# A change to a kernel

A Trainium2 kernel in raw Bass. Each change is traced through the code before it is run; then its result is given, and at the end why.

## The reference

~~~python
import numpy as np
import jax
import jax.numpy as jnp
def _softmax(x, axis=-1):
    return jax.nn.softmax(x, axis=axis)
def _gelu(x):
    return jax.nn.gelu(x, approximate=True)
def _silu(x):
    return jax.nn.silu(x)
def _sigmoid(x):
    return jax.nn.sigmoid(x)
def _layernorm(x, axis=-1, eps=1e-05):
    m = jnp.mean(x, axis=axis, keepdims=True)
    v = jnp.var(x, axis=axis, keepdims=True)
    return (x - m) / jnp.sqrt(v + eps)
def _scatter_add(tgt, idx, src, axis=0):
    return tgt.at[idx].add(src)
def _segment_sum(src, seg, n):
    return jax.ops.segment_sum(src, seg, n)
kernel_name = 'mk_cond_resid_d2_seqx_r4_9cbcfe'
def setup_inputs(seed: int=0):
    np.random.seed(seed)
    _w = jnp.asarray
    def _rec_inputs():
        import jax
        import jax.numpy as jnp
        _rk = jax.random.key(seed)
        x = -0.0003929 + 0.9999 * jax.random.normal(jax.random.fold_in(_rk, 1), (32, 64, 1024), jnp.float32)
        _lenS = 64 - jax.random.randint(jax.random.fold_in(_rk, 7), (32,), 0, max(1, 64 // 4) + 1, jnp.int32)
        _lenS2 = 64 - jax.random.randint(jax.random.fold_in(_rk, 8), (32,), 0, max(1, 64 // 4) + 1, jnp.int32)
        itok_B_78_3631 = jax.random.randint(jax.random.fold_in(_rk, 11), (32,), 78, 908, jnp.int32)
        itok_B_0_23 = jax.random.randint(jax.random.fold_in(_rk, 12), (32,), 0, 24, jnp.int32)
        return (x, itok_B_78_3631, itok_B_0_23)
    x, itok_B_78_3631, itok_B_0_23 = _rec_inputs()
    def _L0_cond_setup():
        import math
        import jax, jax.numpy as jnp
        import numpy as np
        B, H, N, L = (16, 64, 64, 1024)
        DT_MIN, DT_MAX = (0.001, 0.1)
        def _get_kernel(log_dt, C, log_A_real, A_imag, length):
            dt = jnp.exp(log_dt)
            Cc = C[..., 0] + 1j * C[..., 1]
            A = -jnp.exp(log_A_real) + 1j * A_imag
            dtA = A * dt[:, None]
            Ct = Cc * (jnp.exp(dtA) - 1.0) / A
            P = dtA[:, :, None] * jnp.arange(length, dtype=jnp.float32)
            K = 2.0 * jnp.einsum('hn,hnl->hl', Ct, jnp.exp(P)).real
            return K
        key = jax.random.key(seed)
        ks = jax.random.split(key, 5)
        u = jax.random.normal(ks[0], (B, H, L), dtype=jnp.float32)
        log_dt = jax.random.uniform(ks[1], (H,), dtype=jnp.float32) * (math.log(DT_MAX) - math.log(DT_MIN)) + math.log(DT_MIN)
        C = jax.random.normal(ks[2], (H, N, 2), dtype=jnp.float32)
        log_A_real = jnp.log(0.5 * jnp.ones((H, N), dtype=jnp.float32))
        A_imag = math.pi * jnp.broadcast_to(jnp.arange(N, dtype=jnp.float32), (H, N))
        D = jax.random.normal(ks[3], (H,), dtype=jnp.float32)
        length = jax.random.randint(ks[4], (B,), 1, L + 1, dtype=jnp.int32)
        return {'u': u, 'log_dt': log_dt, 'C': C, 'log_A_real': log_A_real, 'A_imag': A_imag, 'D': D, 'length': length}
    _L0_cond_all = _L0_cond_setup()
    _L0_cond_in = {k: v for k, v in _L0_cond_all.items() if k in ('log_dt', 'C', 'log_A_real', 'A_imag', 'D')}
    del _L0_cond_all
    def _L1_cond_setup():
        import jax, jax.numpy as jnp
        import numpy as np
        R = 16
        ALPHA = 32
        SCALING = ALPHA / R
        SLOTS = 32
        IN_F = 1024
        OUT_F = 1024
        B, T = (8, 256)
        key = jax.random.key(seed)
        k1, k2, k3, k4, k5, k6 = jax.random.split(key, 6)
        x = jax.random.normal(k1, (B, T, IN_F), dtype=jnp.float32)
        adapter_mapping = jax.random.randint(k2, (B,), 0, SLOTS, dtype=jnp.int32)
        W = jax.random.normal(k3, (OUT_F, IN_F), dtype=jnp.float32) * 0.02
        b = jax.random.normal(k4, (OUT_F,), dtype=jnp.float32) * 0.02
        lora_As = jax.random.normal(k5, (SLOTS, IN_F, R), dtype=jnp.float32) * 0.02
        lora_Bs = jax.random.normal(k6, (SLOTS, R, OUT_F), dtype=jnp.float32) * 0.02
        return {'x': x, 'adapter_mapping': adapter_mapping, 'W': W, 'b': b, 'lora_As': lora_As, 'lora_Bs': lora_Bs}
    _L1_cond_all = _L1_cond_setup()
    _L1_cond_in = {k: v for k, v in _L1_cond_all.items() if k in ('W', 'b', 'lora_As', 'lora_Bs')}
    del _L1_cond_all
    return {'x': x, 'itok_B_78_3631': itok_B_78_3631, 'itok_B_0_23': itok_B_0_23, 'L0_cond_log_dt': _L0_cond_in['log_dt'], 'L0_cond_C': _L0_cond_in['C'], 'L0_cond_log_A_real': _L0_cond_in['log_A_real'], 'L0_cond_A_imag': _L0_cond_in['A_imag'], 'L0_cond_D': _L0_cond_in['D'], 'L1_cond_W': _L1_cond_in['W'], 'L1_cond_b': _L1_cond_in['b'], 'L1_cond_lora_As': _L1_cond_in['lora_As'], 'L1_cond_lora_Bs': _L1_cond_in['lora_Bs']}
def reference(x, itok_B_78_3631, itok_B_0_23, L0_cond_log_dt, L0_cond_C, L0_cond_log_A_real, L0_cond_A_imag, L0_cond_D, L1_cond_W, L1_cond_b, L1_cond_lora_As, L1_cond_lora_Bs):
    import jax
    import jax.numpy as jnp
    def _L0_cond_ref(u, log_dt, C, log_A_real, A_imag, D, length):
        import math
        import jax, jax.numpy as jnp
        import numpy as np
        B, H, N, L = (16, 64, 64, 1024)
        DT_MIN, DT_MAX = (0.001, 0.1)
        def _get_kernel(log_dt, C, log_A_real, A_imag, length):
            dt = jnp.exp(log_dt)
            Cc = C[..., 0] + 1j * C[..., 1]
            A = -jnp.exp(log_A_real) + 1j * A_imag
            dtA = A * dt[:, None]
            Ct = Cc * (jnp.exp(dtA) - 1.0) / A
            P = dtA[:, :, None] * jnp.arange(length, dtype=jnp.float32)
            K = 2.0 * jnp.einsum('hn,hnl->hl', Ct, jnp.exp(P)).real
            return K
        Bq, Hq, Lq = u.shape
        K = _get_kernel(log_dt, C, log_A_real, A_imag, Lq)
        n = 2 * Lq
        kf = jnp.fft.rfft(K, n=n)
        uf = jnp.fft.rfft(u, n=n)
        y = jnp.fft.irfft(uf * kf[None], n=n)[..., :Lq]
        y = y + u * D[:, None]
        mask = (jnp.arange(Lq)[None, :] < length[:, None]).astype(u.dtype)
        return y * mask[:, None, :]
    def _L1_cond_ref(x, adapter_mapping, W, b, lora_As, lora_Bs):
        import jax, jax.numpy as jnp
        import numpy as np
        R = 16
        ALPHA = 32
        SCALING = ALPHA / R
        SLOTS = 32
        IN_F = 1024
        OUT_F = 1024
        B, T = (8, 256)
        base_out = jnp.einsum('bti,oi->bto', x, W) + b
        A = lora_As[adapter_mapping]
        Bm = lora_Bs[adapter_mapping]
        lora_h = jnp.einsum('bti,bir->btr', x, A)
        lora_out = jnp.einsum('btr,bro->bto', lora_h, Bm)
        return base_out + lora_out * SCALING
    x = x + _L0_cond_ref(x, L0_cond_log_dt, L0_cond_C, L0_cond_log_A_real, L0_cond_A_imag, L0_cond_D, itok_B_78_3631)
    x = x + _L1_cond_ref(x, itok_B_0_23, L1_cond_W, L1_cond_b, L1_cond_lora_As, L1_cond_lora_Bs)
    return x
_drawn_inputs = setup_inputs
def setup_inputs(seed=0):
    import zlib
    import numpy as np
    out = dict(_drawn_inputs(seed))
    spreads = {'L0_cond_log_A_real': (-0.6931471824645996, 0.2)}
    factors = {'L1_cond_b': 5.485}
    for name, (base, spread) in spreads.items():
        noise = np.random.default_rng([zlib.crc32(name.encode()), seed]).standard_normal(out[name].shape)
        drawn = base * np.exp(spread * noise) if base else spread * noise
        out[name] = jnp.asarray(drawn.astype(out[name].dtype))
    for name, factor in factors.items():
        out[name] = (out[name] * factor).astype(out[name].dtype)
    return out
~~~

## The kernel

This version passes the check below. Parts that the changes do not touch are left out, as marked.

~~~python
from contextlib import ExitStack
import concourse.bass as bass
from concourse import mybir
ALU = mybir.AluOpType
ACT = mybir.ActivationFunctionType
AX_X = mybir.AxisListType.X
F32 = mybir.dt.float32
F32R = mybir.dt.float32r
I32 = mybir.dt.int32
P = 128
B, H, L = 32, 64, 1024
N = 64
Q = 128
ND = L // Q
G = 8
NG = H // G
R = 16
SLOTS = 32
NT = B // 2
PI = 3.141592653589793
TWO_PI = 6.2831850
ROUND = 12582912.0
# ... lines 23 to 25 left out
NJ = Q + 1
MA, MB = 8, 16
C_J, C_EYE, C_REV, C_M2, C_OFF, C_OFFX, C_LPOS, C_EXP, C_BM, C_SEL, C_END = (
    0, 129, 257, 385, 449, 450, 451, 459, 483, 611, 613)
def constants():
# ... lines 31 to 50 stand in the diff
            return stack.enter_context(nc.sbuf_tensor(name, shape, dt))
        def sem(name):
# ... lines 53 to 70 stand in the diff
        toep = [sb(f"toep{u}", [P, G, Q], stack=one) for u in range(2)]
# ... lines 72 to 84 stand in the diff
        krow = sb("krow", [G, Q], stack=one)
        zero = hank[0:2 * G, 0, :]
        one.close()
# ... lines 88 to 93 stand in the diff
        h_f32 = sb("h_f32", [2 * R, P], stack=two)
        xs_hi = [sb(f"xs_hi{u}", [P, ND, P], F32R, stack=two) for u in range(2)]
        xs_lo = [sb(f"xs_lo{u}", [P, ND, P], F32R, stack=two) for u in range(2)]
        KB = 3 * 32 + 2
        b_stk = [sb(f"b_stk{u}", [KB, L], F32R, stack=two) for u in range(2)]
# ... lines 99 to 104 stand in the diff
        psV = ctx.enter_context(nc.psum_tensor("psV", [P, 2, 512], F32))
# ... lines 106 to 108 left out
        in_w = sem("in_w")
# ... lines 110 to 120 left out
        turn_ready = sem("turn_ready")
        whole_ready = sem("whole_ready")
        frac_ready = sem("frac_ready")
        sin_ready = sem("sin_ready")
        modes_ready = sem("modes_ready")
        mag_ready = sem("mag_ready")
# ... lines 127 to 133 stand in the diff
        kcol_ready = sem("kcol_ready")
        k_turned = sem("k_turned")
        krow_ready = sem("krow_ready")
        scan_step = sem("scan_step")
        u_copied = sem("u_copied")
# ... lines 139 to 153 stand in the diff
        a_lo_ready = sem("a_lo_ready")
# ... lines 155 to 159 left out
        out_taken = sem("out_taken")
# ... lines 161 to 178 stand in the diff
                sp.wait_ge(k_stored, q * 16 + 16)
                if not first:
                    sp.wait_ge(flipped, q * 2)
                src = bass.AP(tensor=kpad.tensor, offset=u * G * 2 * Q + 1, ap=[[1, P], [2 * Q, G], [1, Q]])
                sp.dma_start(hank[:], src).then_inc(hankel_in, 16)
            sp.dma_start(prm, par).then_inc(in_par, 16)
            sp.dma_start(len_sb[:], lens).then_inc(in_small, 16)
            sp.dma_start(d_sb[:], dvec).then_inc(in_small, 16)
            sp.dma_start(slot_ids[:], slots).then_inc(in_small, 16)
            load_x(0, 0)
            sp.wait_ge(zeros_made, 1)
            sp.dma_start(kpad[:, :, 0:Q].rearrange("u c q -> (u c) q"), zero).then_inc(zeros_stored, 16)
            load_x(1, 1)
            load_w(0)
            sp.wait_ge(zeros_stored, 16)
            hankel(0, 0, first=True)
            def group(g, u, i, more_x=True):
                if more_x:
# ... lines 197 to 225 stand in the diff
                for u in range(2):
# ... lines 227 to 229 left out
            for u in range(2):
                sp.wait_ge(out_stored[u], 16 * (NT // 2 + 1))
        @block.tensor
        def _(pe):
# ... lines 234 to 240 stand in the diff
                        pe.wait_ge(v_ready, half + 1)
                        if half == 0:
# ... lines 243 to 249 stand in the diff
                pe.wait_ge(in_x[u], i * 16 + 16)
                for half in range(2):
# ... lines 252 to 254 left out
                    for k in range(4):
                        c = 4 * half + k
                        mm = pe.matmul(psU[:, c, 0:(ND - 1) * B], vin[:, c, :],
# ... lines 258 to 266 left out
            def flip(q):
                pe.wait_ge(hankel_in, q * 16 + 16)
                for half in range(2):
                    if isinstance(q, int) and q == 0:
                        pe.wait_ge(v_ready, 2 + half + 1)
                    pe.matmul(psV[:, half, :], cst[:, C_REV:C_REV + Q],
                              hank[:, 4 * half:4 * half + 4, :].rearrange("p c j -> p (c j)"),
# ... lines 274 to 288 stand in the diff
            make_v(0)
# ... lines 290 to 306 left out
            def tile(t, u):
# ... lines 308 to 312 left out
                for c in range(ND):
                    for a, v in ((a_hi, xs_hi), (a_lo, xs_hi), (a_hi, xs_lo)):
                        mm = pe.matmul(hp, a[u][:, c, :], v[u][:, c, :],
# ... lines 316 to 331 left out
            with pe.Fori(0, NT // 2) as i:
                for u in range(2):
# ... lines 334 to 354 stand in the diff
                    if not (isinstance(q, int) and q == 0):
                        act.wait_ge(u_ready, q * 2 - 2 + half + 1)
                        act.wait_ge(kcol_ready, q)
                    act.activation(vin[:, 4 * half:4 * half + 4, :].rearrange("p c s -> p (c s)"),
                                   psV[:, half, :], ACT.Copy).then_inc(v_ready, 1)
            def copy_u(q, u):
                for half in range(2):
# ... lines 362 to 364 left out
                    rows = slice(4 * half, 4 * half + 4)
                    act.activation(st[u][:, rows, :, :].rearrange("p c d b -> p c (d b)"),
                                   psU[:, rows, 0:(ND - 1) * B], ACT.Copy).then_inc(u_copied, 1)
            def k_rows(q):
# ... lines 369 to 371 left out
                act.activation(krow[:, 1:Q], psV[0:G, 0, 1:Q], ACT.Copy).then_inc(krow_ready, 1)
                act.activation(krow[:, 0:1], psV[0:G, 0, 0:1], ACT.Identity,
                               bias=d_sb[:, bass.ds(q, 1)]).then_inc(krow_ready, 1)
# ... lines 375 to 408 stand in the diff
            with act.Fori(0, 3) as i:
# ... lines 410 to 433 stand in the diff
                               a_raw[u][:].rearrange("p k (c r) -> p c k r", r=R), ACT.Copy).then_inc(a_hi_ready, 1)
            def take(t, u, i):
                for half in range(2):
                    act.wait_ge(out_ready, t * 2 + 4 + half + 1)
                    if half == 0:
                        act.wait_ge(out_stored[u], i * 16 + 16)
# ... lines 440 to 446 stand in the diff
                for u in range(2):
# ... lines 448 to 456 left out
        def _(dve):
# ... lines 458 to 461 left out
            def mark(ins):
                count[0] += 1
                ins.then_inc(dve_step, 1)
# ... lines 465 to 502 stand in the diff
                dve.wait_ge(u_copied, q * 2 + 2)
                if not (isinstance(q, int) and q == 0):
                    dve.wait_ge(scan_step, base)
                for d in range(1, ND - 1):
                    done = base + 5 * (d - 1)
                    if d > 1:
                        fill()
                        dve.wait_ge(scan_step, done)
                    dve.tensor_tensor(sa[:], s[:, :, d - 1, :], own, ALU.mult).then_inc(scan_step, 1)
                    dve.tensor_tensor(sx[0:N], s[N:P, :, d - 1, :], cross[N:P], ALU.mult).then_inc(scan_step, 1)
                    dve.tensor_tensor(sx[N:P], s[0:N, :, d - 1, :], cross[0:N], ALU.mult).then_inc(scan_step, 1)
                    dve.wait_ge(scan_step, done + 1)
                    dve.tensor_tensor(s[:, :, d, :], s[:, :, d, :], sa[:], ALU.add).then_inc(scan_step, 1)
                    fill()
                    dve.wait_ge(scan_step, done + 4)
                    dve.tensor_tensor(s[:, :, d, :], s[:, :, d, :], sx[:], ALU.add).then_inc(scan_step, 1)
                while fillers:
                    fill()
            dt, ea, decay, theta, tanh, eq = (col(k) for k in range(6))
            are, args = col(6), col(8, 4)
# ... lines 523 to 528 stand in the diff
            dve.wait_ge(in_par, 16)
            step(dve.tensor_scalar(k2, logs, LOG2E, ROUND, ALU.mult, ALU.add))
# ... lines 531 to 540 left out
            dve.scalar_tensor_tensor(decay, ea, -1.0, dt, ALU.mult, ALU.mult).then_inc(rates_ready, 1)
            dve.wait_ge(rates_ready, 2)
            dve.tensor_scalar(freq[:, 0:H], theta, 1.0 / (2 * PI), None, ALU.mult).then_inc(freq_ready, 1)
# ... lines 544 to 550 stand in the diff
            mark(dve.tensor_scalar(args[:, 0:H], f, float(Q), 0.25, ALU.mult, ALU.add))
            mark(dve.tensor_scalar(args[:, H:2 * H], f, float(Q), cst[:, C_OFFX:C_OFFX + 1], ALU.mult, ALU.add))
            step(dve.tensor_copy(args[:, 2 * H:3 * H], f))
            wh = col(12, 3)
# ... lines 555 to 561 stand in the diff
            step(dve.reciprocal(om, om))
# ... lines 563 to 569 left out
            sq, cosm, nr, ni, m1, m2, m3, m4 = (col(k) for k in (20, 21, 12, 13, 14, 15, 17, 18))
# ... lines 571 to 577 left out
            mark(dve.tensor_tensor(m2, ni, wi, ALU.mult))
            mark(dve.tensor_tensor(m3, nr, wi, ALU.mult))
# ... lines 580 to 622 stand in the diff
                                  a_raw[u][:].rearrange("p k (c r) -> p c k r", r=R),
                                  a_hi[u][:].bitcast(F32).rearrange("p c (k r) -> p c k r", k=2),
                                  ALU.subtract).then_inc(a_lo_ready, 1)
            def stack_b(t, u, i):
                dve.wait_ge(in_b[u], i * 32 + 32)
# ... lines 628 to 633 left out
            def stack_h(t, u):
# ... lines 635 to 639 left out
                dve.tensor_tensor(h_stk[u][64:96, :], hp, own, ALU.mult).then_inc(h_step, 1)
# ... lines 641 to 648 stand in the diff
            rows = slice(3 * 32, KB)
            hi = b_stk[0][rows, :]
            step(dve.tensor_copy(hi, bias[rows, :]))
            step(dve.tensor_tensor(bias_t[rows, :], bias[rows, :], hi.bitcast(F32), ALU.subtract))
            step(dve.tensor_scalar(bias[rows, :], hi.bitcast(F32), cst[rows, C_SEL:C_SEL + 1], None, ALU.mult))
            for u in range(2):
# ... lines 655 to 661 stand in the diff
                    stack_h(t, u)
# ... lines 663 to 668 stand in the diff
            stack_b(NT - 1, 1, NT // 2 - 1)
# ... lines 670 to 678 stand in the diff
                else:
                    pool.wait_ge(modes_ready, 1)
                t = modes[:, bass.ds(q * G, G), :]
                pool.tensor_tensor(mag[:, :, 1:NJ].rearrange("p c (m n) -> p c m n", m=MA),
                                   t[:, :, MB:MB + MA].unsqueeze(3).to_broadcast([P, G, MA, MB]),
                                   t[:, :, 0:MB].unsqueeze(2).to_broadcast([P, G, MA, MB]),
                                   ALU.mult).then_inc(mag_ready, 1)
            def rotation(q):
                if not (isinstance(q, int) and q == 0):
                    pool.wait_ge(v_made, q * 2)
                else:
                    pool.wait_ge(coef_ready, 4)
                pool.tensor_tensor(rot[:].rearrange("p c a n -> p (c a) n"),
                                   cst[:, C_M2:C_M2 + N].unsqueeze(1).to_broadcast([P, 2 * G, N]),
                                   coef[:, bass.ds(q * G, G), :].rearrange("p c a -> p (c a)").unsqueeze(2)
# ... lines 694 to 718 stand in the diff
            pool.memset(credit[0:1, 4:5], 0.0).then_inc(out_stored[1], 16)
# ... lines 720 to 722 left out
            for c in range(G):
                ins = pool.tensor_scalar(turn[:, c, :], cst[:, C_J:C_J + NJ], freq[:, c:c + 1],
# ... lines 725 to 733 left out
            pool.tensor_tensor(col(22), col(22), col(23), ALU.add).then_inc(two_c, 1)
# ... lines 735 to 753 stand in the diff
# ... lines 754 to 756 left out
    ld = np.broadcast_to(a["L0_cond_log_dt"][None, :], (P, H))
# ... lines 758 to 763 stand in the diff
        "dvec": np.ascontiguousarray(a["L0_cond_D"].reshape(NG, G).T),
# ... lines 765 to 774 left out
    args = [nc.dram_tensor(n, v.shape, mybir.dt.from_np(v.dtype), kind="ExternalInput").ap()
# ... lines 776 to 780 left out
~~~

## The check

Each version is built for the chip and then run in the instruction-level simulator with its race detector on. The run must end, and the outputs must be finite and agree with the reference within bounds. A version can fail by a data race, a semaphore race, a deadlock, NaN or inf, wrong values, a read of memory that it has not written, or a refusal by the build. The simulator fills memory that was never written with NaN and refuses most reads of bytes that still belong to an earlier tile. The race detector takes semaphore waits and drains, with what follows from them, as order. Queue order serves between TensorE's matmuls and transposes, except in the row-tile case below; on another engine it does not order a compute instruction's write after an earlier compute instruction's read, whatever the distance. It also counts as data races, when nothing orders them, two engines on one PSUM bank and 32-partition quadrant, reads included; two matmuls from different row tiles of one tiling mode into one bank and quadrant; and two Pool instructions in which different Q7 cores both read or both write the same 16 partitions, the cores being counted from each operand's start partition. A wait on an engine's compute instruction covers its earlier compute instructions. Most reads of SBUF or PSUM bytes last written under another tensor's name are refused, padding included.

## Change 1, to the kernel above

~~~diff
--- before.py
+++ after.py
@@ -31,20 +31,20 @@
     import numpy as np
     c = np.zeros((P, C_END), np.float32)
     p = np.arange(P)
-    c[:, C_J:C_J + NJ] = np.arange(NJ)
+    c[:, C_J:C_J + NJ] = Q - np.arange(NJ)
     c[:, C_EYE:C_EYE + P] = np.eye(P)
     c[:, C_REV:C_REV + P] = np.eye(P)[::-1]
     c[:, C_M2:C_M2 + N] = (p[:, None] % N == np.arange(N)[None, :])
     c[:, C_OFF] = np.where(p < N, 0.25, 0.5)
     c[:, C_OFFX] = np.where(p < N, 0.0, 0.5)
     c[:, C_LPOS:C_LPOS + ND] = p[:, None] + Q * np.arange(ND)[None, :]
-    c[:, C_EXP:C_EXP + MB] = 1 + np.arange(MB)
-    c[:, C_EXP + MB:C_EXP + MB + MA] = MB * np.arange(MA)
+    c[:, C_EXP:C_EXP + MB] = MB - np.arange(MB)
+    c[:, C_EXP + MB:C_EXP + MB + MA] = MB * (MA - 1 - np.arange(MA))
     c[:2 * R, C_BM:C_BM + P] = 2.0 * (p[:2 * R, None] // R == np.arange(P)[None, :] // H)
     c[3 * 32, C_SEL] = 1.0
     c[3 * 32 + 1, C_SEL + 1] = 1.0
     return c
-def conv_then_lora(nc, xT, par, dvec, lens, slots, wT, bias2, loraA, loraB, consts, out):
+def conv_then_lora(nc, xT, xB, par, dvec, lens, slots, wT, bias2, loraA, loraB, consts, out):
     kpad = nc.dram_tensor("kpad", [2, G, 2 * Q], F32, kind="Internal").ap()
     with ExitStack() as ctx:
         def sb(name, shape, dt=F32, stack=ctx):
@@ -53,18 +53,21 @@
             return ctx.enter_context(nc.semaphore(name))
         x = sb("x", [P, H, ND * B])
         w_hi = sb("w_hi", [P, ND, L], F32R)
+        before = ExitStack()
+        w_raw = sb("w_raw", [P, ND, L], stack=before)
+        before.close()
         w_lo = sb("w_lo", [P, ND, L], F32R)
         cst = sb("cst", [P, C_END])
         slot_ids = sb("slot_ids", [1, B], I32)
         credit = sb("credit", [1, 8])
+        mask = sb("mask", [P, ND, B])
         one = ExitStack()
-        modes = sb("modes", [P, H, MB + MA], stack=one)
+        modes = sb("modes", [P, H + G, MB + MA], stack=one)
         mag = sb("mag", [P, G, NJ], stack=one)
         turn = sb("turn", [P, G, NJ], stack=one)
         phase = sb("phase", [P, G, NJ], stack=one)
-        w_raw = sb("w_raw", [P, L], stack=one)
-        exps = [sb(f"exps{u}", [P, G, NJ], stack=one) for u in range(2)]
-        exps_rev = sb("exps_rev", [P, G, Q], stack=one)
+        exps = [sb(f"exps{u}", [P, G, Q], stack=one) for u in range(2)]
+        exps_rev = sb("exps_rev", [P, G, NJ], stack=one)
         vin = sb("vin", [P, G, P], stack=one)
         rot = sb("rot", [P, G, 2, N], stack=one)
         hank = sb("hank", [P, G, Q], stack=one)
@@ -72,13 +75,11 @@
         st = [sb(f"st{u}", [P, G, ND - 1, B], stack=one) for u in range(2)]
         sa = sb("sa", [P, G, B], stack=one)
         sx = sb("sx", [P, G, B], stack=one)
-        ym = [sb(f"ym{u}", [P, 2, ND * B], stack=one) for u in range(2)]
         prm = exps[1][:].rearrange("p g j -> p (g j)")[:, 0:5 * H].rearrange("p (k h) -> p k h", k=5)
         freq = sb("freq", [P, H + G], stack=one)
         lam_own = sb("lam_own", [P, H], stack=one)
         lam_cross = sb("lam_cross", [P, H], stack=one)
-        coef = sb("coef", [P, H, 2], stack=one)
-        mask = sb("mask", [P, ND, B], stack=one)
+        coef = sb("coef", [P, H + G, 2], stack=one)
         len_sb = sb("len_sb", [P, B], I32, stack=one)
         d_sb = sb("d_sb", [G, NG], stack=one)
         kcol = sb("kcol", [P, G], stack=one)
@@ -88,6 +89,7 @@
         two = ExitStack()
         a_raw = [sb(f"a_raw{u}", [P, 2, P], stack=two) for u in range(2)]
         b_raw = [sb(f"b_raw{u}", [2 * R, L], stack=two) for u in range(2)]
+        xt = [sb(f"xt{u}", [P, ND, 2, H], stack=two) for u in range(2)]
         a_hi = [sb(f"a_hi{u}", [P, ND, 2 * R], F32R, stack=two) for u in range(2)]
         a_lo = [sb(f"a_lo{u}", [P, ND, 2 * R], F32R, stack=two) for u in range(2)]
         res = [sb(f"res{u}", [P, L], stack=two) for u in range(2)]
@@ -99,6 +101,7 @@
         h_stk = [sb(f"h_stk{u}", [KB, P], F32R, stack=two) for u in range(2)]
         bias = sb("bias", [KB, L], stack=two)
         bias_t = sb("bias_t", [KB, L], stack=two)
+        zt = sb("zt", [P, ND, 2, H], stack=two)
         two.close()
         psU = ctx.enter_context(nc.psum_tensor("psU", [P, G, 256], F32))
         psY = ctx.enter_context(nc.psum_tensor("psY", [P, 2, 512], F32))
@@ -127,7 +130,7 @@
         coef_ready = sem("coef_ready")
         rot_ready = sem("rot_ready")
         exps_ready = sem("exps_ready")
-        rev_ready = sem("rev_ready")
+        fwd_ready = sem("fwd_ready")
         v_made = sem("v_made")
         v_ready = sem("v_ready")
         u_ready = sem("u_ready")
@@ -139,15 +142,17 @@
         pool_step = sem("pool_step")
         two_c = sem("two_c")
         y_ready = sem("y_ready")
-        masked = sem("masked")
-        added = sem("added")
-        last_added = sem("last_added")
+        y_taken = sem("y_taken")
+        mask_ready = sem("mask_ready")
         w_eye = sem("w_eye")
         w_hi_ready = sem("w_hi_ready")
         w_lo_ready = sem("w_lo_ready")
         in_a = [sem(f"in_a{u}") for u in range(2)]
         in_b = [sem(f"in_b{u}") for u in range(2)]
         in_bias = sem("in_bias")
+        in_xt = [sem(f"in_xt{u}") for u in range(2)]
+        z_masked = sem("z_masked")
+        x1_ready = sem("x1_ready")
         xs_hi_ready = sem("xs_hi_ready")
         xs_lo_ready = sem("xs_lo_ready")
         a_hi_ready = sem("a_hi_ready")
@@ -161,18 +166,32 @@
         out_stored = [sem(f"out_stored{u}") for u in range(2)]
         STEPS = 5 * (ND - 2)
         YQ = G // 2
-        A_DRAM = loraA
-        B_DRAM = loraB
-        def wait_x1(eng):
-            eng.wait_ge(added, 2 + (NG - 1) * YQ)
-            eng.wait_ge(last_added, YQ)
+        def wait_layer1(eng):
+            eng.wait_ge(y_taken, 2 + NG * YQ)
+        def phase_free(eng, q):
+            eng.wait_ge(turn_ready, q + 1)
+            if not (isinstance(q, int) and q == 0):
+                eng.wait_ge(exps_ready, q * 2)
+        def fractions(eng, q):
+            eng.tensor_scalar(phase[:], turn[:], ROUND, -ROUND, ALU.add, ALU.add).then_inc(whole_ready, 1)
+            eng.wait_ge(whole_ready, q + 1)
+            eng.tensor_tensor(phase[:], turn[:], phase[:], ALU.subtract).then_inc(frac_ready, 1)
+        def powers(eng, q, half):
+            eng.wait_ge(sin_ready, q + 1)
+            eng.wait_ge(mag_ready, q + 2)
+            if not (isinstance(q, int) and q == 0):
+                eng.wait_ge(v_made, q * 2 - 2 + half + 1)
+                eng.wait_ge(fwd_ready, q * 2 - 2 + half + 1)
+            rows = slice(4 * half, 4 * half + 4)
+            eng.tensor_tensor(exps_rev[:, rows, :], phase[:, rows, :], mag[:, rows, :],
+                              ALU.mult).then_inc(exps_ready, 1)
         block = ctx.enter_context(nc.Block())
         @block.sync
         def _(sp):
             def load_x(g, u):
                 sp.dma_start(x[:, bass.ds(g * G, G), :], xT[:, bass.ds(g * G, G), :]).then_inc(in_x[u], 16)
             def load_w(g):
-                sp.dma_start(w_raw[:], wT[:, bass.ds(g, 1), :].rearrange("p c o -> p (c o)")).then_inc(in_w, 16)
+                sp.dma_start(w_raw[:, bass.ds(g, 1), :], wT[:, bass.ds(g, 1), :]).then_inc(in_w, 16)
             def hankel(q, u, first=False):
                 sp.wait_ge(krow_ready, q * 2 + 2)
                 sp.dma_start(kpad[u, :, Q:2 * Q], krow[:]).then_inc(k_stored, 16)
@@ -197,29 +216,35 @@
                     sp.wait_ge(in_x[u], i * 16 + 16)
                     load_x(g + 2, u)
                 hankel(g + 1, 1 - u)
-                sp.wait_ge(w_lo_ready, g + 1)
+                sp.wait_ge(in_w, g * 16 + 16)
                 load_w(g + 1)
             with sp.Fori(0, 3) as i:
                 for u in range(2):
                     group(i * 2 + u, u, i)
             group(6, 0, 3, more_x=False)
+            def load_xt(t, u):
+                sp.dma_start(xt[u][:].rearrange("p d b h -> p (d b h)"), xB[bass.ds(t * P, P), :]).then_inc(in_xt[u], 16)
             def load_ab(t, u):
                 for k in range(2):
                     s = sp.value_load(slot_ids[0:1, bass.ds(t * 2 + k, 1)], min_val=0, max_val=SLOTS - 1)
                     sp.dma_start(a_raw[u][:, k, :],
-                                 A_DRAM[bass.ds(s, 1)].rearrange("s p f -> (s p) f")).then_inc(in_a[u], 16)
+                                 loraA[bass.ds(s, 1)].rearrange("s p f -> (s p) f")).then_inc(in_a[u], 16)
                     sp.dma_start(b_raw[u][R * k:R * k + R, :],
-                                 B_DRAM[bass.ds(s, 1)].rearrange("s r f -> (s r) f")).then_inc(in_b[u], 16)
-            sp.wait_ge(exps_ready, 2 * NG)
-            load_ab(0, 0)
-            load_ab(1, 1)
-            wait_x1(sp)
+                                 loraB[bass.ds(s, 1)].rearrange("s r f -> (s r) f")).then_inc(in_b[u], 16)
+            sp.wait_ge(mag_ready, NG + 2)
+            sp.wait_ge(sin_ready, NG + 1)
+            for u in range(2):
+                load_xt(u, u)
+                load_ab(u, u)
+            wait_layer1(sp)
             sp.dma_start(bias[3 * 32:KB, :], bias2).then_inc(in_bias, 16)
             def tile(t, u, last=False):
                 if not last:
                     sp.wait_ge(a_lo_ready, t + 1)
                     sp.wait_ge(b_ready, t + 1)
                     load_ab(t + 2, u)
+                    sp.wait_ge(xs_lo_ready, t + 1)
+                    load_xt(t + 2, u)
                 sp.wait_ge(out_taken, t * 2 + 4 + 2)
                 sp.dma_start(out[bass.ds(t * P, P), :], res[u][:]).then_inc(out_stored[u], 16)
             with sp.Fori(0, NT // 2 - 1) as i:
@@ -234,7 +259,7 @@
             def make_v(q):
                 pe.wait_ge(rot_ready, q + 1)
                 for half in range(2):
-                    pe.wait_ge(rev_ready, q * 2 + half + 1)
+                    pe.wait_ge(exps_ready, q * 2 + half + 1)
                     if not isinstance(q, int):
                         pe.wait_ge(toep_ready, q * 2 - 2 + half + 1)
                     elif q == 1:
@@ -243,7 +268,7 @@
                             pe.wait_ge(krow_ready, 2)
                     for k in range(4):
                         c = 4 * half + k
-                        mm = pe.matmul(psV[:, half, k * P:(k + 1) * P], exps_rev[:, c, :],
+                        mm = pe.matmul(psV[:, half, k * P:(k + 1) * P], exps_rev[:, c, 1:NJ],
                                        rot[:, c, :, :].rearrange("p a n -> p (a n)"), start=True, stop=True)
                     mm.then_inc(v_made, 1)
             def inject(q, u, i):
@@ -274,15 +299,17 @@
                               start=True, stop=True).then_inc(flipped, 1)
             def outputs(g, u):
                 pe.wait_ge(toep_ready, g * 2 + 2)
-                pe.wait_ge(scan_step, g * STEPS + STEPS)
+                pe.wait_ge(fwd_ready, g * 2 + 2)
                 for r in range(YQ):
-                    pe.wait_ge(masked, g * YQ + r + 1)
+                    pe.wait_ge(y_taken, g * YQ + r + 1)
                     for k in range(2):
                         c = 2 * r + k
                         pe.matmul(psY[:, r % 2, k * 256:(k + 1) * 256], toep[u][:, c, :],
                                   x[:, bass.ds(g * G + c, 1), :].rearrange("p a f -> p (a f)"),
                                   start=True, stop=False)
-                        mm = pe.matmul(psY[:, r % 2, k * 256 + B:(k + 1) * 256], exps[u][:, c, 1:NJ],
+                        if c == 0:
+                            pe.wait_ge(scan_step, g * STEPS + STEPS)
+                        mm = pe.matmul(psY[:, r % 2, k * 256 + B:(k + 1) * 256], exps[u][:, c, :],
                                        st[u][:, c, :, :].rearrange("p d b -> p (d b)"), start=False, stop=True)
                     mm.then_inc(y_ready, 1)
             pe.wait_ge(in_small, 64)
@@ -334,21 +361,24 @@
                     tile(i * 2 + u, u)
         @block.scalar
         def _(act):
-            def turns(q):
+            def turns(q, part=range(G)):
                 act.wait_ge(frac_ready, q)
-                for c in range(G):
+                for c in part:
                     a = act.activation(turn[:, c, :], cst[:, C_J:C_J + NJ], ACT.Identity,
                                        bias=cst[:, C_OFF:C_OFF + 1], scale=freq[:, bass.ds(q * G + c, 1)])
-                a.then_inc(turn_ready, 1)
+                if c == G - 1:
+                    a.then_inc(turn_ready, 1)
             def sines(q):
                 act.wait_ge(frac_ready, q + 1)
                 act.activation(phase[:], phase[:], ACT.Sin, scale=TWO_PI).then_inc(sin_ready, 1)
-            def reverse(q, u, half):
-                act.wait_ge(exps_ready, q * 2 + half + 1)
-                if not (isinstance(q, int) and q == 0):
-                    act.wait_ge(v_made, q * 2 - 2 + half + 1)
-                rows = slice(4 * half, 4 * half + 4)
-                act.activation(exps_rev[:, rows, :], exps[u][:, rows, Q - 1::-1], ACT.Copy).then_inc(rev_ready, 1)
+            def forward(q, u):
+                for half in range(2):
+                    act.wait_ge(exps_ready, q * 2 + half + 1)
+                    if half == 0 and not isinstance(q, int):
+                        act.wait_ge(y_ready, q * YQ - YQ)
+                    rows = slice(4 * half, 4 * half + 4)
+                    act.activation(exps[u][:, rows, :], exps_rev[:, rows, Q - 1::-1],
+                                   ACT.Copy).then_inc(fwd_ready, 1)
             def copy_v(q):
                 for half in range(2):
                     act.wait_ge(v_made, q * 2 + half + 1)
@@ -375,34 +405,37 @@
             def copy_toep(q, u, half):
                 act.wait_ge(flipped, q * 2 + half + 1)
                 if half == 0 and not (isinstance(q, int) and q < 2):
-                    act.wait_ge(masked, q * YQ - YQ + 2)
+                    act.wait_ge(y_ready, q * YQ - YQ)
                 act.activation(toep[u][:, 4 * half:4 * half + 4, :].rearrange("p c j -> p (c j)"),
                                psV[:, half, :], ACT.Copy).then_inc(toep_ready, 1)
             def split_w(g):
                 act.wait_ge(w_eye, g + 1)
-                act.activation(w_hi[:, bass.ds(g, 1), :].rearrange("p c o -> p (c o)"), w_raw[:],
+                act.activation(w_hi[:, bass.ds(g, 1), :], w_raw[:, bass.ds(g, 1), :],
                                ACT.Copy).then_inc(w_hi_ready, 1)
+            def take_y(g, r):
+                act.wait_ge(y_ready, g * YQ + r + 1)
+                act.activation(x[:, bass.ds(g * G + 2 * r, 2), :],
+                               psY[:, r % 2, :].rearrange("p (a f) -> p a f", a=2), ACT.Copy).then_inc(y_taken, 1)
             act.dma_start(cst[:], consts).then_inc(in_small, 16)
             tmp = st[1][:].rearrange("p g d b -> p (g d b)")
             act.wait_ge(rates_ready, 2)
             act.activation(tmp[:, 4 * H:5 * H], tmp[:, 2 * H:3 * H], ACT.Tanh, scale=0.5).then_inc(act_param, 1)
             act.activation(tmp[:, 5 * H:6 * H], tmp[:, 2 * H:3 * H], ACT.Exp, scale=float(Q)).then_inc(act_param, 1)
             act.wait_ge(lam_args, 1)
-            act.activation(modes[:], modes[:], ACT.Exp).then_inc(modes_ready, 1)
+            act.activation(modes[:, 0:H, :], modes[:, 0:H, :], ACT.Exp).then_inc(modes_ready, 1)
             act.wait_ge(lam_args, 2)
             act.activation(tmp[:, 8 * H:12 * H], tmp[:, 8 * H:12 * H], ACT.Sin, scale=TWO_PI).then_inc(act_param, 1)
             sines(0)
             turns(1)
-            for half in range(2):
-                reverse(0, 0, half)
+            forward(0, 0)
+            sines(1)
             copy_v(0)
-            sines(1)
+            turns(2)
             copy_u(0, 0)
             k_rows(0)
-            for half in range(2):
-                reverse(1, 1, half)
+            forward(1, 1)
             copy_v(1)
-            turns(2)
+            sines(2)
             copy_u(1, 1)
             for half in range(2):
                 copy_toep(0, 0, half)
@@ -410,24 +443,33 @@
                 for u in range(2):
                     g = i * 2 + u
                     k_rows(g + 1)
-                    sines(g + 2)
-                    turns(g + 3)
+                    turns(g + 3, range(0, G // 2))
+                    take_y(g, 0)
+                    turns(g + 3, range(G // 2, G))
+                    take_y(g, 1)
+                    take_y(g, 2)
                     split_w(g)
+                    take_y(g, 3)
                     for half in range(2):
                         copy_toep(g + 1, 1 - u, half)
-                        reverse(g + 2, u, half)
+                    sines(g + 3)
                     copy_v(g + 2)
+                    forward(g + 2, u)
                     copy_u(g + 2, u)
             k_rows(7)
             split_w(6)
+            for r in range(YQ):
+                take_y(6, r)
             for half in range(2):
                 copy_toep(7, 1, half)
             split_w(7)
+            for r in range(YQ):
+                take_y(7, r)
             def split_x(t, u):
                 act.wait_ge(out_ready, t * 2 + 2)
-                act.activation(xs_hi[u][:].rearrange("p d (b h) -> p d b h", b=2),
-                               x[:].rearrange("p h (d b) -> p d b h", b=B)[:, :, bass.ds(t * 2, 2), :],
-                               ACT.Copy).then_inc(xs_hi_ready, 1)
+                act.wait_ge(x1_ready, t + 1)
+                act.activation(xs_hi[u][:].rearrange("p d f -> p (d f)"),
+                               xt[u][:].rearrange("p d b h -> p (d b h)"), ACT.Copy).then_inc(xs_hi_ready, 1)
             def split_a(t, u, i):
                 act.wait_ge(in_a[u], i * 32 + 32)
                 act.activation(a_hi[u][:].rearrange("p c (k r) -> p c k r", k=2),
@@ -440,7 +482,7 @@
                     act.activation(res[u][:, 512 * half:512 * half + 512],
                                    psU[:, 4 * u + 2 * half:4 * u + 2 * half + 2, :].rearrange("p a f -> p (a f)"),
                                    ACT.Copy).then_inc(out_taken, 1)
-            wait_x1(act)
+            wait_layer1(act)
             split_x(0, 0)
             split_a(0, 0, 0)
             with act.Fori(0, NT // 2 - 1) as i:
@@ -465,38 +507,18 @@
             tmp = st[1][:].rearrange("p g d b -> p (g d b)")
             def col(k, n=1):
                 return tmp[:, k * H:(k + n) * H]
-            def whole(q):
-                dve.wait_ge(turn_ready, q + 1)
-                dve.tensor_scalar(phase[:], turn[:], ROUND, -ROUND, ALU.add, ALU.add).then_inc(whole_ready, 1)
-            def powers(q, u, half):
-                dve.wait_ge(sin_ready, q + 1)
-                dve.wait_ge(mag_ready, q + 2)
-                if not isinstance(q, int):
-                    dve.wait_ge(y_ready, q * YQ - YQ)
-                rows = slice(4 * half, 4 * half + 4)
-                dve.tensor_tensor(exps[u][:, rows, :], phase[:, rows, :], mag[:, rows, :],
-                                  ALU.mult).then_inc(exps_ready, 1)
             def sum_k(q):
                 dve.wait_ge(v_ready, q * 2 + 2)
                 if not (isinstance(q, int) and q == 0):
                     dve.wait_ge(k_turned, q)
                 dve.tensor_reduce(kcol[:], vin[:, :, 0:N], AX_X, ALU.add).then_inc(kcol_ready, 1)
-            def mask_y(g, r):
-                dve.wait_ge(y_ready, g * YQ + r + 1)
-                if isinstance(g, int) and g == NG - 1 and r >= 2:
-                    dve.wait_ge(last_added, r - 1)
-                else:
-                    dve.wait_ge(added, g * YQ + r + 1)
-                m = mask[:].rearrange("p d b -> p (d b)").unsqueeze(1).to_broadcast([P, 2, ND * B])
-                dve.tensor_tensor(ym[r % 2][:], psY[:, r % 2, :].rearrange("p (a f) -> p a f", a=2), m,
-                                  ALU.mult).then_inc(masked, 1)
             def scan(q, u, fillers):
                 base = q * STEPS
                 fillers = list(fillers)
                 def fill():
-                    if fillers:
-                        f, *args = fillers.pop(0)
-                        f(*args)
+                    piece = fillers.pop(0) if fillers else None
+                    if piece:
+                        piece[0](*piece[1:])
                 s = st[u]
                 own = lam_own[:, bass.ds(q * G, G)].unsqueeze(2).to_broadcast([P, G, B])
                 cross = lam_cross[:, bass.ds(q * G, G)].unsqueeze(2).to_broadcast([P, G, B])
@@ -523,6 +545,8 @@
             cr, ci, aim = prm[:, 3, :], prm[:, 4, :], prm[:, 2, :]
             dve.memset(zero, 0.0).then_inc(zeros_made, 1)
             dve.memset(mag[:, :, 0:1], 1.0).then_inc(mag_ready, 1)
+            mark(dve.memset(modes[:, H:H + G, :], 0.0))
+            mark(dve.memset(coef[:, H:H + G, :], 0.0))
             step(dve.memset(freq[:, H:H + G], 0.0))
             logs = prm[:, 0:2, :].rearrange("p k h -> p (k h)")
             k2, r2, q2_, p2 = col(12, 2), col(14, 2), col(16, 2), col(18, 2)
@@ -544,7 +568,7 @@
             dve.tensor_scalar(are, ea, -1.0, None, ALU.mult).then_inc(freq_ready, 1)
             dve.wait_ge(in_small, 64)
             jm = cst[:, C_EXP:C_EXP + MA + MB].unsqueeze(1).to_broadcast([P, H, MA + MB])
-            dve.tensor_tensor(modes[:], decay.unsqueeze(2).to_broadcast([P, H, MA + MB]), jm,
+            dve.tensor_tensor(modes[:, 0:H, :], decay.unsqueeze(2).to_broadcast([P, H, MA + MB]), jm,
                               ALU.mult).then_inc(lam_args, 1)
             dve.wait_ge(freq_ready, 2)
             f = freq[:, 0:H]
@@ -555,7 +579,8 @@
             step(dve.tensor_scalar(wh, args[:, 0:3 * H], ROUND, -ROUND, ALU.add, ALU.add))
             step(dve.tensor_tensor(args[:, 0:3 * H], args[:, 0:3 * H], wh, ALU.subtract))
             dve.tensor_scalar(args[:, 3 * H:4 * H], args[:, 2 * H:3 * H], 0.5, None, ALU.mult).then_inc(lam_args, 1)
-            whole(0)
+            phase_free(dve, 0)
+            fractions(dve, 0)
             om, em1 = col(15), col(16)
             dve.wait_ge(act_param, 1)
             step(dve.tensor_scalar(om, tanh, -1.0, 1.0, ALU.mult, ALU.add))
@@ -580,43 +605,41 @@
             mark(dve.tensor_tensor(m4, ni, wr, ALU.mult))
             mark(dve.tensor_tensor(lam_own[:], s_own, eq, ALU.mult))
             step(dve.tensor_tensor(lam_cross[:], s_cross, eq, ALU.mult))
-            dve.tensor_tensor(coef[0:N, :, 0], m1[0:N, :], m2[0:N, :], ALU.subtract).then_inc(coef_ready, 1)
-            dve.tensor_tensor(coef[0:N, :, 1], m3[0:N, :], m4[0:N, :], ALU.add).then_inc(coef_ready, 1)
-            dve.tensor_tensor(coef[N:P, :, 0], m3[N:P, :], m4[N:P, :], ALU.add).then_inc(coef_ready, 1)
-            dve.tensor_tensor(coef[N:P, :, 1], m2[N:P, :], m1[N:P, :], ALU.subtract).then_inc(coef_ready, 1)
-            powers(0, 0, 0)
-            powers(0, 0, 1)
+            dve.tensor_tensor(coef[0:N, 0:H, 0], m1[0:N, :], m2[0:N, :], ALU.subtract).then_inc(coef_ready, 1)
+            dve.tensor_tensor(coef[0:N, 0:H, 1], m3[0:N, :], m4[0:N, :], ALU.add).then_inc(coef_ready, 1)
+            dve.tensor_tensor(coef[N:P, 0:H, 0], m3[N:P, :], m4[N:P, :], ALU.add).then_inc(coef_ready, 1)
+            dve.tensor_tensor(coef[N:P, 0:H, 1], m2[N:P, :], m1[N:P, :], ALU.subtract).then_inc(coef_ready, 1)
+            powers(dve, 0, 0)
+            powers(dve, 0, 1)
             dve.tensor_tensor(mask[:], cst[:, C_LPOS:C_LPOS + ND].unsqueeze(2).to_broadcast([P, ND, B]),
-                              len_sb[:].unsqueeze(1).to_broadcast([P, ND, B]), ALU.is_lt).then_inc(masked, 2)
-            dve.wait_ge(masked, 2)
-            whole(1)
+                              len_sb[:].unsqueeze(1).to_broadcast([P, ND, B]), ALU.is_lt).then_inc(mask_ready, 1)
+            phase_free(dve, 1)
+            fractions(dve, 1)
+            powers(dve, 1, 0)
+            powers(dve, 1, 1)
             sum_k(0)
-            powers(1, 1, 0)
-            powers(1, 1, 1)
-            whole(2)
-            scan(0, 0, [])
-            sum_k(1)
+            scan(0, 0, [None, None, None, None, (sum_k, 1)])
             with dve.Fori(0, 3) as i:
                 for u in range(2):
                     g = i * 2 + u
-                    scan(g + 1, 1 - u, [(mask_y, g, r) for r in range(YQ)]
-                         + [(powers, g + 2, u, 0), (powers, g + 2, u, 1), (whole, g + 3)])
-                    sum_k(g + 2)
-            scan(7, 1, [(mask_y, 6, r) for r in range(YQ)])
-            for r in range(YQ):
-                mask_y(7, r)
-                dve.wait_ge(masked, 2 + 7 * YQ + r + 1)
-                d = x[:, 7 * G + 2 * r:7 * G + 2 * r + 2, :]
-                dve.tensor_tensor(d, d, ym[r % 2][:], ALU.add).then_inc(last_added, 1)
-            wait_x1(dve)
+                    scan(g + 1, 1 - u, [None] * 9 + [(sum_k, g + 2)])
+            scan(7, 1, [])
+            wait_layer1(dve)
+            def make_x1(t, u, i):
+                z = x[:].rearrange("p h (d b) -> p d b h", b=B)[:, :, bass.ds(t * 2, 2), :]
+                m = mask[:, :, bass.ds(t * 2, 2)].unsqueeze(3).to_broadcast([P, ND, 2, H])
+                dve.tensor_tensor(zt[:], z, m, ALU.mult).then_inc(z_masked, 1)
+                dve.wait_ge(in_xt[u], i * 16 + 16)
+                dve.wait_ge(z_masked, t + 1)
+                dve.tensor_tensor(xt[u][:].rearrange("p d b h -> p (d b h)"),
+                                  xt[u][:].rearrange("p d b h -> p (d b h)"),
+                                  zt[:].rearrange("p d b h -> p (d b h)"), ALU.add).then_inc(x1_ready, 1)
             def low_x(t, u):
                 dve.wait_ge(xs_hi_ready, t + 1)
-                src = x[:].rearrange("p h (d b) -> p d b h", b=B)
-                for k in range(2):
-                    ins = dve.tensor_tensor(xs_lo[u][:, :, k * H:(k + 1) * H],
-                                            src[:, :, bass.ds(t * 2 + k, 1), :].rearrange("p d b h -> p d (b h)"),
-                                            xs_hi[u][:, :, k * H:(k + 1) * H].bitcast(F32), ALU.subtract)
-                ins.then_inc(xs_lo_ready, 1)
+                dve.tensor_tensor(xs_lo[u][:].rearrange("p d f -> p (d f)"),
+                                  xt[u][:].rearrange("p d b h -> p (d b h)"),
+                                  xs_hi[u][:].rearrange("p d f -> p (d f)").bitcast(F32),
+                                  ALU.subtract).then_inc(xs_lo_ready, 1)
             def low_a(t, u):
                 dve.wait_ge(a_hi_ready, t + 1)
                 dve.tensor_tensor(a_lo[u][:].rearrange("p c (k r) -> p c k r", k=2),
@@ -641,8 +664,11 @@
                 dve.wait_ge(h_step, t * 4 + 3)
                 dve.tensor_tensor(h_stk[u][32:64, :], h_f32[:], h_stk[u][0:32, :].bitcast(F32),
                                   ALU.subtract).then_inc(h_step, 1)
+            dve.wait_ge(mask_ready, 1)
+            make_x1(0, 0, 0)
             low_x(0, 0)
             low_a(0, 0)
+            make_x1(1, 1, 0)
             for u in range(2):
                 mark(dve.memset(h_stk[u][3 * 32:KB, :].bitcast(F32), 1.0))
             dve.wait_ge(in_bias, 16)
@@ -655,7 +681,6 @@
                 step(dve.scalar_tensor_tensor(b_stk[u][rows, :], bias_t[rows, :], cst[rows, C_SEL + 1:C_SEL + 2],
                                               bias[rows, :], ALU.mult, ALU.add))
             stack_b(0, 0, 0)
-            dve.wait_ge(w_lo_ready, NG)
             with dve.Fori(0, NT // 2 - 1) as i:
                 for u in range(2):
                     t = i * 2 + u
@@ -663,6 +688,7 @@
                     low_x(t + 1, 1 - u)
                     low_a(t + 1, 1 - u)
                     stack_b(t + 1, 1 - u, i + u)
+                    make_x1(t + 2, u, i + 1)
             stack_h(NT - 2, 0)
             low_x(NT - 1, 1)
             low_a(NT - 1, 1)
@@ -670,9 +696,6 @@
             stack_h(NT - 1, 1)
         @block.gpsimd
         def _(pool):
-            def fraction(q):
-                pool.wait_ge(whole_ready, q + 1)
-                pool.tensor_tensor(phase[:], turn[:], phase[:], ALU.subtract).then_inc(frac_ready, 1)
             def magnitude(q):
                 if not (isinstance(q, int) and q == 0):
                     pool.wait_ge(exps_ready, q * 2)
@@ -694,25 +717,13 @@
                                    .to_broadcast([P, 2 * G, N]), ALU.mult).then_inc(rot_ready, 1)
             def eye_w(g):
                 pool.wait_ge(in_w, g * 16 + 16)
-                d = w_raw[:, bass.ds(g * Q, Q)]
-                pool.tensor_tensor(d, d, cst[:, C_EYE:C_EYE + P], ALU.add).then_inc(w_eye, 1)
+                d = w_raw[:, bass.ds(g, 1), bass.ds(g * Q, Q)]
+                pool.tensor_tensor(d, d, cst[:, C_EYE:C_EYE + P].unsqueeze(1), ALU.add).then_inc(w_eye, 1)
             def low_w(g):
                 pool.wait_ge(w_hi_ready, g + 1)
-                pool.tensor_tensor(w_lo[:, bass.ds(g, 1), :].rearrange("p c o -> p (c o)"), w_raw[:],
-                                   w_hi[:, bass.ds(g, 1), :].rearrange("p c o -> p (c o)").bitcast(F32),
+                pool.tensor_tensor(w_lo[:, bass.ds(g, 1), :], w_raw[:, bass.ds(g, 1), :], w_hi[:, bass.ds(g, 1), :].bitcast(F32),
                                    ALU.subtract).then_inc(w_lo_ready, 1)
-            def add_y(g, r):
-                pool.wait_ge(masked, g * YQ + r + 3)
-                d = x[:, bass.ds(g * G + 2 * r, 2), :]
-                pool.tensor_tensor(d, d, ym[r % 2][:], ALU.add).then_inc(added, 1)
-            def weights_and_sums(g):
-                eye_w(g)
-                add_y(g, 0)
-                add_y(g, 1)
-                low_w(g)
-                add_y(g, 2)
-                add_y(g, 3)
-            pool.memset(credit[0:1, 0:1], 0.0).then_inc(added, 2)
+            pool.memset(credit[0:1, 0:1], 0.0).then_inc(y_taken, 2)
             pool.memset(credit[0:1, 1:2], 0.0).then_inc(out_ready, 4)
             pool.memset(credit[0:1, 2:3], 0.0).then_inc(out_taken, 4)
             pool.memset(credit[0:1, 3:4], 0.0).then_inc(out_stored[0], 16)
@@ -735,19 +746,26 @@
             pool.tensor_tensor(col(24), col(24), col(25), ALU.add).then_inc(two_c, 1)
             pool.tensor_tensor(col(26), col(26), col(27), ALU.subtract).then_inc(two_c, 1)
             for q in range(2):
-                fraction(q)
                 magnitude(q)
                 rotation(q)
+            phase_free(pool, 2)
+            magnitude(2)
+            fractions(pool, 2)
+            rotation(2)
             with pool.Fori(0, 3) as i:
                 for u in range(2):
                     g = i * 2 + u
-                    fraction(g + 2)
-                    magnitude(g + 2)
-                    rotation(g + 2)
-                    weights_and_sums(g)
-            weights_and_sums(6)
-            eye_w(7)
-            low_w(7)
+                    eye_w(g)
+                    powers(pool, g + 2, 0)
+                    powers(pool, g + 2, 1)
+                    phase_free(pool, g + 3)
+                    magnitude(g + 3)
+                    fractions(pool, g + 3)
+                    low_w(g)
+                    rotation(g + 3)
+            for g in range(6, 8):
+                eye_w(g)
+                low_w(g)
 def kernel(**inputs):
     import numpy as np
     import concourse.bacc as bacc
@@ -758,6 +776,8 @@
     c = a["L0_cond_C"]
     arrays = {
         "xT": np.ascontiguousarray(a["x"].reshape(B, H, ND, Q).transpose(3, 1, 2, 0).reshape(Q, H, ND * B)),
+        "xB": np.ascontiguousarray(a["x"].reshape(NT, 2, H, ND, Q).transpose(0, 4, 3, 1, 2)
+                                   .reshape(NT * Q, ND * 2 * H)),
         "par": np.ascontiguousarray(np.stack(
             [ld, both(a["L0_cond_log_A_real"].T), both(a["L0_cond_A_imag"].T),
              both(c[:, :, 0].T), both(c[:, :, 1].T)], axis=1)),
~~~

### Trace

1. The diff, in order.
- constants: `C_J` becomes `Q - np.arange(NJ)`; the `C_EXP` columns become `MB - arange` and `MB*(MA-1-arange)`.
- Allocation: `w_raw` becomes [P,ND,L], closed before `w_lo`, so the two share bytes. `mask` moves out, `modes` and `coef` gain G rows, `exps` is Q wide, `exps_rev` NJ wide, `ym` goes, `xt` and `zt` come.
- Semaphores: `fwd_ready`, `y_taken`, `mask_ready`, `in_xt`, `z_masked`, `x1_ready` replace `rev_ready`, `masked`, `added`, `last_added`.
- Helpers `wait_layer1`, `phase_free`, `fractions`, `powers`, the last writing `exps_rev`.
- SP: `load_w` by slice, early `load_xt`/`load_ab`, new waits.
- PE: `make_v` reads `exps_rev[:, c, 1:NJ]`; `outputs` waits on `fwd_ready` and `y_taken`.
- ACT: `forward` replaces `reverse`; `take_y` overwrites `x`; `split_x` reads `xt`.
- DVE: padding memsets, `make_x1`, shorter fillers, the `w_lo_ready` wait dropped.
- Pool: `powers` and `fractions` come over, `add_y` goes.
- Host: `xB` added.

2. `w_raw`/`w_lo` aliasing. Does a load destroy a finished `w_lo` slice? `load_w(g+1)` fills slice g+1 only, and `low_w(g)` writes slice g from the same addresses after `w_hi_ready` g+1, hence after ACT read it. Reads of `w_raw` precede the `w_lo` write of that slice. No refused name is read.

3. Space. Region one loses 4 KiB of `w_raw`, 4 KiB of `ym` and `mask`, and gains under 1 KiB; the moved `mask` costs 1 KiB outside. Region two adds 12 KiB and reaches 69,120 bytes, while one ends near 70.6 KB. The permanent part is about 131.7 KB, giving about 202 KB against about 208 KiB. The Trainium skill puts usable SBUF near 208 KiB a partition, so it fits.

4. Early loads into region two. `a_raw`, `b_raw`, `xt` cover 0 to 18432, over `modes` (0–6912), `mag` (–11040), `turn` (–15168) and part of `phase` (–19296). SP waits `mag_ready` 10: one memset plus magnitudes 0..8 gives exactly 10. It waits `sin_ready` 9: sines 0,1,2 and 3..8 give 9. Sines 8 follows fractions 8, the last reader of `turn`; powers 7 precede magnitude 8 through `exps_ready` 16. All four old buffers are finished with by then.

5. Extra pass 8. Magnitude 8 reads `modes[64:72]` and rotation 8 reads `coef[64:72]`: are they written? DVE memsets both before `lam_args` and `coef_ready`. Rotation 8 writes `rot` late, over bytes `xs_hi` and `xs_lo` take; ACT's `split_w(6)` waits `w_eye` 7, behind rotation 8 on Pool, before the `take_y` calls that `wait_layer1` counts. Ordered.

6. Does the new order deadlock? Trip g=0: Pool `powers(2)` needs `sin_ready` 3, `mag_ready` 4, `v_made` 3 and 4, `fwd_ready` 3 and 4, all from the prologue. `fractions(3)` needs `turn_ready` 4, from ACT's `turns(3)`, whose own wait is for `frac_ready` 3; its second half also stands behind `take_y(0, 0)`. ACT `sines(3)` then has `frac_ready` 4. `forward(2)` wants `y_ready` 4, already passed by `take_y(0,3)`. In the middle, g=3, the same relations hold three higher, and g=5 ends with sines 8. The printed waits make no cycle; part of PE's order is left out.

7. `psY` and `y_taken`. With credit 2, bank n%2 is rewritten once take n-2 is done: `outputs` at n=4g+r waits n+1, which is credit 2 plus n-1 takes. ACT cannot increment before the credit, since its first take needs `y_ready`, which needs the first PE wait. No semaphore race here.

8. `zt` is single. Can `make_x1(t+2)` write it before the add of `make_x1(t+1)` has read it? `low_x(t+1)` in between waits `xs_hi_ready` t+2, and ACT's `split_x(t+1)` waits `x1_ready` t+2. Closed. `load_xt(t+2)` waits `xs_lo_ready` t+1, the last read of `xt[u]`. The dropped DVE wait on `w_lo_ready` could matter to PE's reads of `w_lo`; the PE lines that could carry their own wait are left out.

9. Index algebra of the powers. Phase column j now carries power 128-j. `make_v` uses columns 1..128, powers 127..0, as the old reversed copy did. `forward` takes columns 127..0, powers 1..128, as the old `exps[.., 1:NJ]` did. The angle side is consistent, provided the magnitudes follow the same order.

10. Do they? `modes` n = 16-n for n=0..15, and the MA part is 16*(7-m), so the product at k=16m+n has exponent 128-k, k=0..127. That fits columns 0..127 with column 128 equal to 1. The lines that place it are untouched by the diff: `pool.tensor_tensor(mag[:, :, 1:NJ]...` and `dve.memset(mag[:, :, 0:1], 1.0)`. So `mag[j]` has power 129-j for j=1..128, and `mag[0]` is 1.

11. By hand: column 128 should be power 0, magnitude 1, and gets e^decay. Column 1 should be power 127 and gets 128. Column 0 should be power 128 and gets 1. In the old constants `mag[1+k]` had exponent 1+k and `mag[0]` power 0, agreeing with C_J = j; only the old order agrees with these two lines.

12. Size. decay is about -0.5*dt, dt from 0.001 to 0.1, so the factor reaches about 0.95. Column 0 becomes `exps[:, :, 127]`, applied to the carried state for the last position of every 128-block: 1 in place of e^-6.4 for the fastest heads. `coef` and `lam_own` come from unchanged paths and cancel nothing. The error is of the order of the convolution itself at those positions, and everything stays finite.

13. Weighing: aliasing, early loads and credits close on printed waits; a race on `w_lo` is only possible, behind unprinted PE lines. The magnitude shift is certain on every schedule. The run should end with finite, wrong outputs.

Verdict before the run: it gives wrong values (chance of passing: 4 in 100).

### Result

The version gave wrong values.

~~~text
output 0 (32, 64, 1024): relative error 3.246e-02 (under 2e-2 is asked for); farthest at (8, 27, 383): -8.057348251342773 for -1.519587516784668
~~~

## Trying a fix

Steps 10 to 12 found this: magnitudes sit one column late. Position 383, the last of its 128-block, is where `exps[:, :, 127]` takes 1 for power 128; that fits the 3.246e-02 against 2e-2. The reversed `C_EXP` products need columns 0 to 127, the one column 128.

~~~diff
--- before.py
+++ after.py
@@ -545,5 +545,5 @@
             cr, ci, aim = prm[:, 3, :], prm[:, 4, :], prm[:, 2, :]
             dve.memset(zero, 0.0).then_inc(zeros_made, 1)
-            dve.memset(mag[:, :, 0:1], 1.0).then_inc(mag_ready, 1)
+            dve.memset(mag[:, :, Q:NJ], 1.0).then_inc(mag_ready, 1)
             mark(dve.memset(modes[:, H:H + G, :], 0.0))
             mark(dve.memset(coef[:, H:H + G, :], 0.0))
@@ -703,5 +703,5 @@
                     pool.wait_ge(modes_ready, 1)
                 t = modes[:, bass.ds(q * G, G), :]
-                pool.tensor_tensor(mag[:, :, 1:NJ].rearrange("p c (m n) -> p c m n", m=MA),
+                pool.tensor_tensor(mag[:, :, 0:Q].rearrange("p c (m n) -> p c m n", m=MA),
                                    t[:, :, MB:MB + MA].unsqueeze(3).to_broadcast([P, G, MA, MB]),
                                    t[:, :, 0:MB].unsqueeze(2).to_broadcast([P, G, MA, MB]),
~~~

Product k = 16m+n now lands in column k with exponent 128-k, as `C_J` has it, and column 128 holds magnitude 1. The two writes stay disjoint and together cover every column of `mag`; shapes, waits, counts and space are unchanged. The failing run ended with a comparison of values, not a race or deadlock. A second value error hidden under the first is the remaining risk, a small one since the other index paths agree in the trace. Chance of passing: 95 in 100.

The patched version passed the check.

The pass confirms the column shift as the fault, and the patch cures it: both factors of a column now carry the same power. It adds no wait and gives up no part of the change. The two hunks were tested together only, so neither is proven alone; the patched version was not run on a chip.

## Why change 1 failed

The deciding rule is arithmetic in the code: in `powers`, the magnitude and the phase of a column must carry the same power. Before the change, ascending `C_J` and `C_EXP` agreed with the product placed from column 1 and the ones in column 0; reversing both tables without moving those two writes broke that. A chip would compute the same wrong products (not run).

The trace in hindsight. The forecast was right, and recounting confirms steps 10 and 11. Step 3 is false in "about 131.7 KB" and "about 202 KB": the listed tensors sum to 134,708 bytes permanent plus 70,560 in region one, 205,268 in all, still below about 208 KiB. Region two's 69,120 holds. Step 12's "every 128-block" is false for the first block: the `exps` product is written from column `k * 256 + B` on, so that block takes no carried state. Step 6 leaned on left-out PE order, and step 8's doubt about `w_lo` on left-out PE lines. The patched version keeps the aliasing, still lacks DVE's `w_lo_ready` wait and passed, so the checker found no fault in either; what orders PE's reads of `w_lo` after Pool's writes stands in left-out lines.

To carry over. When a change reorders or shifts a table of powers, recompute the exponent of every column on each factor, and check that the slice receiving the product and the column filled apart from it still agree with the other factor.
